# A change to a kernel

A Trainium2 kernel in raw Bass. Each change is traced through the code before it is run; then its result is given, and at the end why.

## The inputs

From the reference program:

~~~python
kernel_name = 'mk_adaln_d2_jaxref_r8_752c05'
~~~

The reference program's inputs, by name, type and shape:

~~~text
L0_attn_x: float32 [8, 512, 128]
L0_attn_in_proj_w: float32 [772, 128]
L0_attn_conv_w: float32 [512, 4]
L0_attn_conv_b: float32 [512]
L0_attn_dt_bias: float32 [4]
L0_attn_A_log: float32 [4]
L0_attn_D: float32 [4]
L0_attn_norm_w: float32 [256]
L0_attn_out_proj_w: float32 [128, 256]
L0_ffn_gate_w: float32 [8, 128]
L0_ffn_W1: float32 [8, 128, 128]
L0_ffn_b1: float32 [8, 128]
L0_ffn_W2: float32 [8, 128, 128]
L0_ffn_b2: float32 [8, 128]
L0_c: float32 [8, 128]
L0_wmod: float32 [128, 768]
L1_attn_Wq: float32 [128, 128]
L1_attn_bq: float32 [128]
L1_attn_Wk: float32 [128, 128]
L1_attn_bk: float32 [128]
L1_attn_Wv: float32 [128, 128]
L1_attn_bv: float32 [128]
L1_attn_Wo: float32 [128, 128]
L1_attn_bo: float32 [128]
L1_ffn_Wr: float32 [8, 128]
L1_ffn_br: float32 [8]
L1_ffn_W1: float32 [8, 512, 128]
L1_ffn_b1: float32 [8, 512]
L1_ffn_W2: float32 [8, 128, 512]
L1_ffn_b2: float32 [8, 128]
L1_ffn_gamma: float32 [128]
L1_ffn_beta: float32 [128]
L1_c: float32 [8, 128]
L1_wmod: float32 [128, 768]
~~~

## The kernel

This version passes the check below. Parts that the changes do not touch are left out, as marked.

~~~python
from contextlib import ExitStack
import concourse.bass as bass
from concourse import mybir
P = 128
F32 = mybir.dt.float32
F32R = mybir.dt.float32r
I32 = mybir.dt.int32
U32 = mybir.dt.uint32
ALU = mybir.AluOpType
ACT = mybir.ActivationFunctionType
AX = mybir.AxisListType
NB = 8
SEQ = 512
NC = SEQ // P
NT = NB * NC
D = 128
DI = 256
NH = 4
HD = DI // NH
NTAP = 4
NE = 8
FF = 512
NG = FF // P
EPS = 1e-5
CAP = int(1.25 * NB * SEQ / NE)
NTOK = NB * SEQ
REGION = NTOK + P
TILES = 2 * NTOK // P + NE
ROW = D + 4
class Chip:
    def __init__(self, nc, a, ctx):
        self.nc, self.a, self.ctx = nc, a, ctx
        self.bank = [ctx.enter_context(nc.psum_tensor(f"bank{i}", [P, 512], F32)) for i in range(8)]
        self.S = {}
        self.base = {}
        self.retired = []
        sb = lambda name, shape, dt=F32: ctx.enter_context(nc.sbuf_tensor(name, shape, dt))
# ... lines 38 to 43 left out
        self.mod = sb("mod", [P, 2, 6, NB])
        self.rows = sb("rows", [P, NB, 6, D])
        self.gate_rows = self.rows[:, :, 3:6, :].rearrange("p b k d -> p k b d")
        self.mod_rows = nc.dram_tensor("mod_rows", (NB, 6 * D), F32).ap()
        self.lg = sb("lg", [P, NT, NE])
# ... lines 49 to 53 left out
        self.queue = nc.dram_tensor("queue", (NE * REGION + NE * P, ROW), F32).ap()
        self.results = nc.dram_tensor("results", (2 * NTOK + 2 * NE * P, D), F32).ap()
# ... lines 56 to 60 left out
        self.br = sb("br", [P, NE])
    def expert_weights(self, ctx):
        sb = lambda name, shape: ctx.enter_context(self.nc.sbuf_tensor(name, shape, F32))
        self.w1 = sb("w1", [P, NE, FF + NG])
        self.w2 = sb("w2", [P, NE, NG, D])
        self.b2 = sb("b2", [P, NE, D])
        self.gamma, self.beta = sb("gamma", [P, D]), sb("beta", [P, D])
        self.gg, self.gb = sb("gg", [P, NB, D]), sb("gb", [P, NB, D])
    def sems(self, names, counting_on=()):
        for n in names:
            self.S[n] = self.ctx.enter_context(self.nc.semaphore(n))
        for n in counting_on:
            old, stands_at = self.retired.pop(0) if self.retired else (None, 0)
            self.S[n] = self.S[old] if old else self.ctx.enter_context(self.nc.semaphore(n))
            self.base[n] = stands_at
    def wait(self, e, name, n):
        if not isinstance(n, int) or n > 0:
            e.wait_ge(self.S[name], n + self.base[name] if name in self.base else n)
    def alone(self, e, s):
        if not isinstance(s, int):
            e.nop(nofuse=True)
def bc3(ap, n, m):
    return ap.rearrange("p (h o) -> p h o", o=1).broadcast_to([P, n, m])
def mixer(nc, k, a):
    x, h_all, ident, mod, lg, bank, S, rows = k.x, k.h_all, k.ident, k.mod, k.lg, k.bank, k.S, k.rows
    half_neg, eps, wait = k.half_neg, k.eps, k.wait
    RES_G, RES_B, GA0, GB0, GA1, GB1 = range(6)
    ROOT_EPS = 16.0 * EPS ** 0.5
    with ExitStack() as ctx:
        def sb(name, shape, dt=F32):
            return ctx.enter_context(nc.sbuf_tensor(name, shape, dt))
# ... lines 92 to 113 left out
        W = 2 * 6 * D
# ... lines 115 to 127 left out
        BEGIN, END = -2 * NC - 2, NT + 4
        chunk = lambda t: 0 <= t < NT
        def slots(body):
            for s in range(BEGIN, END):
                body(s, s // NC, s % NC)
# ... lines 133 to 157 left out
        def hv(ap):
            return ap.rearrange("p (h o) -> p h o", h=NH)
        def over_rows(ap, n):
            return ap.rearrange("p (o d) -> p o d", o=1).broadcast_to([P, n, D])
# ... lines 162 to 200 left out
            def body(s, b, c):
                if s == -7:
                    pool.wait_ge(S["w_in2"], 16 * 6)
                    for i in range(2):
                        ins = g_.tensor_scalar(wo[:, i, :], wo[:, i, :], norm_w[:, i:i + 1], None, ALU.mult)
                    ins.then_inc(S["set_pool"], 1)
                    for i in range(2):
                        ins = g_.tensor_tensor(diag_d[:, i, :], ident[:], d_bc[:, i * P:i * P + P], ALU.mult)
                    ins.then_inc(S["set_diag"], 1)
                t = s - 1
                if chunk(t) and t % NC in (1, 2):
                    wait(pool, "s_state", n_y(t))
                    wait(pool, "o_r", seventh["cum", t // NC] + 1)
                    wait(pool, "s_state", n_y(t))
                    at = (t % NC) * NH
                    g_.tensor_tensor(hv(state_d[:]), hv(state[:]), bc3(ctot[:, (t // NC) % 2, 1, at:at + NH], NH, HD), ALU.mult).then_inc(S["s_sd"], 1)
                if b + 1 < NB and c == 3 and b >= -1:
                    f = b + 1
                    pool.wait_ge(S[f"rows_in{f}"], 16)
                    pool.wait_ge(S["set_pool"], 2)
                    if f >= 2:
                        wait(pool, "o_w", seventh["out", NC * (f - 1) + 1] + 1)
                    g_.tensor_tensor(wo_g[:, f % 2], wo[:], over_rows(rows[:, f, GA0, :], 2), ALU.mult).then_inc(S["s_wog"], 1)
                t = s - 3
                if chunk(t):
                    wait(pool, "l2_ve", t + 1)
                    wait(pool, "l2_xn", t - 1)
                    g_.tensor_tensor(rs2[:, t % 2, :], ve2[:], half_neg[:, 0:1], ALU.pow).then_inc(S["l2_rs"], 1)
                t = s - 1
                if chunk(t):
                    wait(pool, "s_ss", t + 1)
                    wait(pool, "o_x", t - 1)
                    g_.tensor_tensor(rr[:, t % 2, :], ss[:, t % 2, :], half_neg[:, 0:1], ALU.pow).then_inc(S["s_rr"], 1)
                if b >= -1 and b + 1 < NB and c > 0:
                    f = b + 1
                    wait(pool, "l1_xn", f + 1)
                    if c == 1:
                        pool.wait_ge(S[f"rows_in{f}"], 16)
                        wait(pool, "res_x", f)
                        g_.tensor_tensor(rt[:], xn1[:, f % 2], over_rows(rows[:, f, RES_G, :], NC), ALU.mult).then_inc(S["res_1"], 1)
                    elif c == 2:
                        wait(pool, "res_1", f + 1)
                        g_.tensor_tensor(rt[:], rt[:], over_rows(rows[:, f, RES_B, :], NC), ALU.add).then_inc(S["res_2"], 1)
                    else:
                        wait(pool, "res_2", f + 1)
                        g_.tensor_tensor(x[:, f * NC:f * NC + NC, :], x[:, f * NC:f * NC + NC, :], rt[:], ALU.add).then_inc(S["res_x"], 1)
                g = b + 3
                if g < NB and c == 2:
                    wait(pool, "l1_ve", g + 1)
                    wait(pool, "l1_nm", g)
                    wait(pool, "l1_xn", g)
                    g_.tensor_tensor(rs1[:], ve1[:], half_neg[:], ALU.pow).then_inc(S["l1_rs"], 1)
# ... lines 253 to 262 left out
            def z_leaves(f, i):
                n = ring["z", f, i]
                wait(act, "f_mm", n + 1)
                wait(act, "d_raw", f)
                if f == 1:
                    wait(act, "w_mul", NTAP)
                if f >= 2:
                    wait(act, "s_yz", NC * (f - 2) + i + 1)
                ac.activation(dtr[:, i * NH:i * NH + NH], bank[n % 2][:, DI:DI + NH], ACT.Copy)
                ac.activation(zs[:, f % 2, i, :], bank[n % 2][:, 0:DI], ACT.Silu).then_inc(S["f_ev"], 1)
# ... lines 273 to 367 left out
        def _(dve):
            v = nc.vector
            n = [0]
            def step(ins):
                n[0] += 1
                ins.then_inc(S["c_gate"], 1)
                dve.wait_ge(S["c_gate"], n[0])
            def body(s, b, c):
# ... lines 376 to 435 left out
                    v.tensor_tensor(hv(xdt[:, s % 2, :]), hv(bank[2][:, 0:DI]), bc3(dt[:, q, c * NH:c * NH + NH], NH, HD), ALU.mult).then_inc(S["s_xdt"], 1)
# ... lines 437 to 535 left out
                if front and c == 1:
                    wait(dve, "d_ln", f + 1)
                    wait(dve, "s_xdt", NC * (f - 1) if f >= 1 else 0)
                    v.scalar_tensor_tensor(out=dt[:, f % 2, :], in0=dtw[:], scalar=0.0, in1=dtl[:], op0=ALU.max, op1=ALU.add).then_inc(S["d_dt"], 1)
                if chunk(t):
# ... lines 541 to 547 left out
                if chunk(s - 4):
                    wait(dve, "o_r", seventh["out", s] + 1)
                    v.max(mx[:, s % 2, :], lg[:, s - 4, :]).then_inc(S["r_mx"], 1)
                if chunk(t):
                    wait(dve, "l2_ag", t + 1)
# ... lines 553 to 559 left out
                if chunk(s - 4):
                    wait(dve, "r_mx", s - 3)
                    v.max_index(mi[:, s - 4, :], mx[:, s % 2, :], lg[:, s - 4, :]).then_inc(S["r_mi"], 1)
            slots(body)
            dve.wait_ge(S["r_mi"], NT)
# ... lines 565 to 573 left out
            def split3(dst, l_hi, l_lo, r_hi, r_lo, first, last):
                t_.matmul(dst, l_hi, r_hi, start=first, stop=False)
                t_.matmul(dst, l_lo, r_hi, start=False, stop=False)
                return t_.matmul(dst, l_hi, r_lo, start=False, stop=last)
            def z(f, i):
                n = ring["z", f, i]
                wait(pe, "f_ev", n - 1)
                wait(pe, "h_lo", f + 1)
                wait(pe, "w_lo", 1)
                at = slice(3 + i * P, 3 + i * P + P)
                split3(bank[n % 2][:, 0:DI + NH], h_hi[:, f % 2, at], h_lo[:, f % 2, at], wz_hi[:], wz_lo[:], True, True).then_inc(S["f_mm"], 1)
            def conv(f, c, taps):
                n = ring["conv", f, c]
                wait(pe, "f_ev", n - 1)
                wait(pe, "w_lo", NTAP + 1)
                for j in taps:
                    mm = split3(bank[n % 2][:], wc_hi[:, j, c * P:c * P + P], wc_lo[:, j, c * P:c * P + P],
                                h_hi[:, f % 2, j:j + SEQ], h_lo[:, f % 2, j:j + SEQ], j == 0, j == NTAP - 1)
                if taps[-1] == NTAP - 1:
                    mm.then_inc(S["f_mm"], 1)
# ... lines 594 to 707 left out
def l0_experts(nc, k, a):
    x, h_all, ones, lg, ix, bank, S = k.x, k.h_all, k.ones, k.lg, k.ix, k.bank, k.S
    wait, alone = k.wait, k.alone
    k.sems(("g_step", "g_cnt", "g_flag", "g_in", "g_sh", "g_exp", "g_comb", "g_hmm", "g_hev", "g_ymm", "g_acc", "g_gated", "g_x"))
    with ExitStack() as ctx:
        sb = lambda name, shape, dt=F32: ctx.enter_context(nc.sbuf_tensor(name, shape, dt))
# ... lines 714 to 719 left out
        def any_expert_kept(e):
            e.wait_ge(S["g_flag"], 1)
            return e.value_load(flag[0:1, 0:1], min_val=0, max_val=1) != 0
        @block.vector
        def _(dve):
            v = nc.vector
            n = [0]
            def step(ins):
                n[0] += 1
                ins.then_inc(S["g_step"], 1)
                dve.wait_ge(S["g_step"], n[0])
# ... lines 731 to 739 left out
            with dve.If(any_expert_kept(dve)):
                step(v.tensor_reduce(peak[:], lg[:], AX.X, ALU.max))
                v.tensor_tensor(ex[:], lg[:], bc3(peak[:], NT, NE), ALU.subtract).then_inc(S["g_sh"], 1)
                dve.wait_ge(S["g_exp"], 1)
                step(v.tensor_reduce(total[:], ex[:], AX.X, ALU.add))
# ... lines 745 to 767 left out
        def _(sp):
            with sp.If(any_expert_kept(sp)):
                for dst, key in ((w1, "g_w1"), (w2, "g_w2"), (b1, "g_b1"), (b2, "g_b2")):
                    sp.dma_start(dst[:], a[key]).then_inc(S["g_in"], 16)
                sp.wait_ge(S["g_in"], 64)
# ... lines 773 to 776 left out
                def sequence(b):
                    wait(pool, "g_acc", (b + 1) * NE * NC)
                    wait(pool, "g_x", b)
                    alone(pool, b)
                    for c in range(NC):
                        ins = g.tensor_tensor(gated[:, c, :], acc[:, 0, c, :], k.gate_rows[:, 0, b, :], ALU.mult)
                    ins.then_inc(S["g_gated"], 1)
                    wait(pool, "g_gated", b + 1)
                    alone(pool, b)
                    g.tensor_tensor(x[:, bass.ds(b * NC, NC), :], x[:, bass.ds(b * NC, NC), :], gated[:], ALU.add).then_inc(S["g_x"], 1)
# ... lines 787 to 790 left out
        def _(act):
            ac = nc.scalar
            with act.If(any_expert_kept(act)):
                act.wait_ge(S["g_sh"], 1)
                ac.activation(ex[:], ex[:], ACT.Exp).then_inc(S["g_exp"], 1)
                act.wait_ge(S["g_in"], 64)
                def sequence(b):
                    for e in range(NE):
                        wait(act, "g_hmm", b * NE + e + 1)
                        alone(act, b)
                        ac.activation(ht[:, e % 2, :], bank[e % 2][:], ACT.Relu, bias=b1[:, e:e + 1]).then_inc(S["g_hev"], 1)
                sequence(0)
                with act.Fori(1, NB) as b:
# ... lines 804 to 811 left out
                def hidden(b, e):
                    wait(pe, "g_hev", b * NE + e)
                    t_.matmul(bank[e % 2][:], w1[:, e, :], h_all[:, b, :], start=True, stop=True).then_inc(S["g_hmm"], 1)
                def sequence(b):
                    hidden(b, 0)
                    for e in range(NE):
                        wait(pe, "g_hev", b * NE + e + 1)
                        wait(pe, "g_acc", (b * NE + e) * NC)
                        for c in range(NC):
                            y = bank[4 + e % 2][:, c * P:c * P + P]
                            t_.matmul(y, ht[:, e % 2, c * P:c * P + P], w2[:, e, :], start=True, stop=False)
                            mm = t_.matmul(y, ones[0:1, :], b2[:, e, :], start=False, stop=True)
                        mm.then_inc(S["g_ymm"], 1)
                        if e + 1 < NE:
                            hidden(b, e + 1)
# ... lines 827 to 829 left out
def layer1(nc, k, a, out):
    x, h_all, ident, mod, ones, bank, S, w1, w2, b2, gg, gb = k.x, k.h_all, k.ident, k.mod, k.ones, k.bank, k.S, k.w1, k.w2, k.b2, k.gg, k.gb
    wait = k.wait
    UN = 8
    USED = 2 * NTOK // P + NE - 1
    k.sems(("l_in", "q_queued", "a_set", "e_step", "e_tab", "e_out")
           + tuple(f"tile_in{i}" for i in range(UN)) + tuple(f"y_out{i}" for i in range(UN)) + tuple(f"y_in{b}" for b in range(NB)),
           counting_on=("u_mm", "u_act", "u_dve", "v_gate", "a_stats", "a_mv", "a_ve", "a_rs", "a_nm", "a_xn",
            "sc_mm", "sc_max", "sc_exp", "p_t", "p_act", "p_dve", "p_rinv", "pv_mm", "x_new",
            "b_stats", "b_mv", "b_ve", "b_rs", "b_xn", "q_max", "q_at", "q_diff", "q_exp", "q_mask", "q_ms", "q_base",
            "q_rank", "q_mr", "q_pos", "q_wa", "q_w0", "q_w1", "f_cnt",
            "x_t", "x_ev", "w_cp", "h_mm", "ht_a", "ht_d", "y_mm", "y_ev", "y_sc",
            "t_sum", "f_stats", "f_mv", "f_ve", "f_rs", "f_nm", "f_n", "f_x", "f_gg", "f_g", "f_x2"))
    with ExitStack() as ctx:
        sb = lambda name, shape, dt=F32: ctx.enter_context(nc.sbuf_tensor(name, shape, dt))
        wq, wk, wv, wo = (k.attn_w[:, i, :] for i in range(4))
        wvT = sb("wvT", [P, P]); bvT = sb("bvT", [P, P]); wvo = sb("wvo", [P, D]); bvo = sb("bvo", [P, D]); bq = sb("bq", [P, 1])
        wvg = sb("wvg", [P, 2, D]); bvg = sb("bvg", [P, 2, D])
        st_a = sb("st_a", [P, NC, 6]); mv_a = sb("mv_a", [P, NC, 2]); ve_a = sb("ve_a", [P, NC]); rs_a = sb("rs_a", [P, NC]); nm_a = sb("nm_a", [P, NC])
# ... lines 849 to 860 left out
        lg4 = sb("lg4", [P, NC, NE]); top = sb("top", [P, NC, NE]); top_i = sb("top_i", [P, NC, NE], U32)
        ediff = sb("ediff", [P, NC]); eexp = sb("eexp", [P, NC]); wa = sb("wa", [P, NC])
        mk = sb("mk", [P, 2, 2, NC, NE]); ms = sb("ms", [P, NC, NE]); base = sb("base", [P, 2, NC + 1, NE])
        rk = sb("rk", [P, NC, NE]); mr = sb("mr", [P, 2, NC, NE]); pos = sb("pos", [P, NB, 2, NC], I32)
        row = sb("row", [P, NT, 2, ROW])
# ... lines 866 to 874 left out
        groups = [(s, 0, NC) for s in range(5)] + [(s, c, 2) for s in range(5, NB) for c in (0, 2)]
        ends_at = {s * NC + c + n - 1: g for g, (s, c, n) in enumerate(groups)}
        end_of = {g: m for m, g in ends_at.items()}
        groups_upto = lambda s: sum(1 for t, _, _ in groups if t <= s)
        BEGIN, END = -9, NT + 6
        chunk = lambda n: 0 <= n < NT
        seq = lambda s: 0 <= s < NB
        def slots(body):
            for m in range(BEGIN, END):
                body(m, m // NC, m % NC)
        use, acts, dves = {}, [0], [0]
        def used(key, reader):
            count = acts if reader == "u_act" else dves
            count[0] += 1
            use[key] = (len(use), reader, count[0])
        for m in range(BEGIN, END):
            b, c = m // NC, m % NC
            if c == 0 and seq(b + 1):
                used(("v", b + 1), "u_dve")
            if c == 1 and seq(b + 2):
                used(("h3", b + 2), "u_act")
            if c == 2 and seq(b + 2):
                used(("q", b + 2), "u_act")
            if c == 3 and seq(b + 2):
                used(("k", b + 2), "u_act")
            if m - 2 in ends_at:
                used(("h4", ends_at[m - 2]), "u_act")
            if m - 3 in ends_at:
                used(("lg", ends_at[m - 3]), "u_dve")
                used(("row", ends_at[m - 3]), "u_act")
            if m - 4 in ends_at:
                used(("rank", ends_at[m - 4]), "u_dve")
        by_number = {n: (reader, at) for n, reader, at in use.values()}
        bank_of = lambda key: bank[(1, 2, 4)[use[key][0] % 3]]
        def bank_free(pe, key):
            n = use[key][0]
            if n >= 3:
                wait(pe, *by_number[n - 3])
        def filled(e, key):
            wait(e, "u_mm", use[key][0] + 1)
        def read(e, key):
            wait(e, *use[key][1:])
        def over_chunks(ap, n=NC):
            return ap.rearrange("p (o d) -> p o d", o=1).broadcast_to([P, n, ap.shape[-1]])
        def expert(e, t):
            return e.value_load(tile_e[0:1, t:t + 1], min_val=0, max_val=NE - 1)
# ... lines 921 to 927 left out
            def starts_at(t):
                return sp.value_load(tile_at[0:1, t:t + 1], min_val=0, max_val=(NE * REGION + NE * P) - P)
# ... lines 930 to 949 left out
        def _(pool):
# ... lines 951 to 953 left out
            g.tensor_scalar(bq[:], k.attn_b[:, 0:1], 0.125, None, ALU.mult).then_inc(S["a_set"], 1)
            def scatter(q, j):
                s, c0, _ = groups[q]
                if j == 0:
                    wait(pool, "q_pos", q + 1)
                    wait(pool, "q_w1", q + 1)
                    read(pool, ("row", q))
                for i in range(2):
                    pool.indirect_dma_start(k.queue, bass.IndirectOffsetOnAxis(ap=pos[:, s, i, c0 + j:c0 + j + 1], axis=0),
                                            row[:, s * NC + c0 + j, i, :], None).then_inc(S["q_queued"], 16)
            def body(m, b, c):
                if m - 1 in ends_at:
                    q = ends_at[m - 1]
                    n = groups[q][2]
                    wait(pool, "b_ve", q + 1)
                    wait(pool, "b_xn", q)
                    g.tensor_tensor(rs_b[:, 0:n], ve_b[:, 0:n], k.half_neg[:, 0:n], ALU.pow).then_inc(S["b_rs"], 1)
                if c == 3 and seq(b + 3):
                    s = b + 3
                    wait(pool, "a_ve", s + 1)
                    wait(pool, "a_nm", s)
                    wait(pool, "a_xn", s)
                    g.tensor_tensor(rs_a[:], ve_a[:], k.half_neg[:], ALU.pow).then_inc(S["a_rs"], 1)
                for j in range(NC):
                    if m - 5 - j in ends_at and j < groups[ends_at[m - 5 - j]][2]:
                        scatter(ends_at[m - 5 - j], j)
            slots(body)
            for t in range(USED):
                c = t % UN
                wait(pool, "y_sc", t + 1)
                pool.indirect_dma_start(k.results, bass.IndirectOffsetOnAxis(ap=xg[:, c, D:D + 1].bitcast(I32), axis=0),
                                        yw[:, c, :], None).then_inc(S[f"y_out{c}"], 16)
                if t % UN == 1 and t // UN < NB:
                    i = t // UN
                    g.tensor_tensor(gg[:, i, :], k.gamma[:], k.gate_rows[:, 2, i, :], ALU.mult)
                    g.tensor_tensor(gb[:, i, :], k.beta[:], k.gate_rows[:, 2, i, :], ALU.mult).then_inc(S["f_gg"], 1)
                if t % UN == UN // 2 and t // UN < NB:
                    i = t // UN
                    wait(pool, "f_gg", i + 1)
                    g.tensor_tensor(x[:, i * NC:(i + 1) * NC, :], x[:, i * NC:(i + 1) * NC, :], over_chunks(gb[:, i, :]), ALU.add).then_inc(S["f_x"], 1)
            for b in range(NB):
                q = b % 2
# ... lines 996 to 1000 left out
        def _(act):
            ac = nc.scalar
            wait(act, "sc_mm", 2)
            ac.activation(wvT[:], bank[0][:, 0:P], ACT.Copy)
            ac.activation(bvT[:], bank[0][:, P:2 * P], ACT.Copy).then_inc(S["sc_exp"], 1)
            def body(m, b, c):
                n = m + 1
                if chunk(n) and n % 2:
                    wait(act, "p_t", n + 1)
                    wait(act, "pv_mm", n - 1)
                    ac.activation(pt[:, n % 3, :], bank[3][:], ACT.Copy).then_inc(S["p_act"], 1)
                n = m + 3
                if chunk(n):
                    wait(act, "sc_max", n + 1)
                    wait(act, "p_t", n - 2)
                    wait(act, "p_rinv", n - 3)
                    ac.activation(pr[:, n % 3, :], bank[5 + n % 2][:], ACT.Exp, bias=nmx[:, n % 2:n % 2 + 1], accum_out=sm[:, n % 4:n % 4 + 1]).then_inc(S["sc_exp"], 1)
                if c == 0 and seq(b + 2):
                    s = b + 2
                    wait(act, "a_nm", s + 1)
                    if s >= 1:
                        filled(act, ("h3", s - 1))
                    for i in range(NC):
                        ins = ac.activation(xn_a[:, i, :], x[:, s * NC + i, :], ACT.Identity, scale=rs_a[:, i:i + 1], bias=nm_a[:, i:i + 1])
                    ins.then_inc(S["a_xn"], 1)
                if c == 1 and seq(b + 2):
                    s = b + 2
                    filled(act, ("h3", s))
                    if s >= 2:
                        filled(act, ("v", s - 2))
                    ac.activation(h3[:, s % 2, :], bank_of(("h3", s))[:], ACT.Identity, scale=mod[:, 1, 1, s:s + 1], bias=mod[:, 1, 0, s:s + 1]).then_inc(S["u_act"], 1)
                if c == 2 and seq(b + 2):
                    s = b + 2
                    filled(act, ("q", s))
                    wait(act, "sc_mm", 2 + NC * (s - 1))
                    if s == 0:
                        wait(act, "a_set", 1)
                    ac.activation(qT[:, s % 2, :], bank_of(("q", s))[:], ACT.Identity, scale=0.125, bias=bq[:]).then_inc(S["u_act"], 1)
                if c == 3 and seq(b + 2):
                    s = b + 2
                    filled(act, ("k", s))
                    wait(act, "sc_mm", 2 + NC * (s - 1))
                    ac.activation(kT[:, s % 2, :], bank_of(("k", s))[:], ACT.Identity, bias=k.attn_b[:, 1:2]).then_inc(S["u_act"], 1)
                if m - 2 in ends_at:
                    q = ends_at[m - 2]
                    s, _, n = groups[q]
                    filled(act, ("h4", q))
                    if q >= 2:
                        filled(act, ("row", q - 2))
                    ac.activation(h4[:, q % 2, 0:n * P], bank_of(("h4", q))[:, 0:n * P], ACT.Identity, scale=mod[:, 1, 4, s:s + 1], bias=mod[:, 1, 3, s:s + 1]).then_inc(S["u_act"], 1)
                if m - 3 in ends_at:
                    q = ends_at[m - 3]
                    s, c0, n = groups[q]
                    wait(act, "q_diff", q + 1)
                    wait(act, "q_w1", q)
                    ac.activation(eexp[:, 0:n], ediff[:, 0:n], ACT.Exp).then_inc(S["q_exp"], 1)
                    filled(act, ("row", q))
                    src = bank_of(("row", q))[:, 0:n * P].rearrange("p (c d) -> p c d", c=n)
                    ac.activation(row[:, s * NC + c0:s * NC + c0 + n, 0, 0:D], src, ACT.Copy)
                    ac.activation(row[:, s * NC + c0:s * NC + c0 + n, 1, 0:D], src, ACT.Copy).then_inc(S["u_act"], 1)
            slots(body)
            def turn(t):
                wait(act, "x_t", t + 1)
                wait(act, "h_mm", 2 * (t - 1))
                ac.activation(xt[:, t % 2, :], bank[t % 2][:, 0:P], ACT.Copy).then_inc(S["x_ev"], 1)
            def weigh(t):
                c = t % UN
                wait(act, "y_ev", t + 1)
                wait(act, f"y_out{c}", 16 * (t // UN))
                ac.activation(yw[:, c, :], ys[:, c, :], ACT.Copy, scale=xg[:, c, D + 1:D + 2]).then_inc(S["y_sc"], 1)
            turn(0)
            turn(1)
            for t in range(-1, USED):
# ... lines 1074 to 1078 left out
                if t + 1 < USED:
# ... lines 1080 to 1082 left out
                    for g in range(NG // 2):
                        ac.activation(ht[:, p, g * P:g * P + P], bank[2 + p][:, g * P:g * P + P], ACT.Relu,
                                      bias=wc[:, p, FF + g:FF + g + 1]).then_inc(S["ht_a"], 1)
            weigh(USED - 1)
            for b in range(NB):
# ... lines 1088 to 1091 left out
                for c in range(NC):
                    ac.activation(nn[:, q, c, :], bank[b % 4][:, c * P:c * P + P], ACT.Identity,
                                  scale=rs[:, q, c:c + 1], bias=nm[:, q, c:c + 1]).then_inc(S["f_n"], 1)
        @block.vector
        def _(dve):
            v = nc.vector
            n_step = [0]
            def step(ins):
                n_step[0] += 1
                ins.then_inc(S["e_step"], 1)
                dve.wait_ge(S["e_step"], n_step[0])
            v.tensor_copy(row[:, :, :, D:D + 1].bitcast(I32), k.dest[:].rearrange("p t (i o) -> p t i o", o=1))
            def body(m, b, c):
# ... lines 1105 to 1122 left out
                    if s >= 2:
                        read(dve, ("v", s - 2))
                    v.tensor_tensor(wvg[:, s % 2, :], wvo[:], k.gate_rows[:, 1, s, :], ALU.mult)
                    v.tensor_tensor(bvg[:, s % 2, :], bvo[:], k.gate_rows[:, 1, s, :], ALU.mult).then_inc(S["v_gate"], 1)
                n = m + 3
                if chunk(n):
                    wait(dve, "sc_mm", n + 3)
                    wait(dve, "sc_exp", n)
                    v.tensor_reduce(nmx[:, n % 2:n % 2 + 1], bank[5 + n % 2][:], AX.X, ALU.max, negate=True).then_inc(S["sc_max"], 1)
                if m - 5 in ends_at:
                    q = ends_at[m - 5]
                    s, c0, n = groups[q]
                    filled(dve, ("rank", q))
                    v.tensor_tensor(rk[:, 0:n], bank_of(("rank", q))[:, 0:n * NE].rearrange("p (c e) -> p c e", c=n), over_chunks(k.starts[:], n), ALU.add).then_inc(S["u_dve"], 1)
                    read(dve, ("rank", q))
                    for i in range(2):
                        ins = v.tensor_tensor(mr[:, i, 0:n], mk[:, q % 2, i, 0:n], rk[:, 0:n], ALU.mult)
                    ins.then_inc(S["q_mr"], 1)
                n = m
                if chunk(n):
                    wait(dve, "sc_exp", n + 2)
                    wait(dve, "x_new", n - 1)
                    v.reciprocal(rinv[:, n % 2:n % 2 + 1], sm[:, n % 4:n % 4 + 1]).then_inc(S["p_rinv"], 1)
                if m - 5 in ends_at:
                    wait(dve, "q_mr", q + 1)
                    with nc.allow_low_precision(reason="whole numbers below 2 ** 24"):
                        v.tensor_reduce(pos[:, s, :, c0:c0 + groups[q][2]], mr[:, :, 0:groups[q][2]], AX.X, ALU.add).then_inc(S["q_pos"], 1)
                if chunk(n):
                    wait(dve, "p_rinv", n + 1)
                    wait(dve, "pv_mm", n + 2)
                    v.scalar_tensor_tensor(out=x[:, n, :], in0=bank[0][:, 0:D], scalar=rinv[:, n % 2:n % 2 + 1],
                                           in1=x[:, n, :], op0=ALU.mult, op1=ALU.add).then_inc(S["x_new"], 1)
                    wait(dve, "x_new", n + 1)
                    wait(dve, "b_mv", n - 1)
                    v.bn_stats(st_b[:, n % 2, :], x[:, n, :]).then_inc(S["b_stats"], 1)
                if c == 0 and seq(b + 1):
                    s = b + 1
# ... lines 1160 to 1162 left out
                    v.tensor_tensor(vv[:, s % 2], bank_of(("v", s))[:].rearrange("p (c d) -> p c d", c=NC), over_chunks(bvg[:, s % 2, :]),
                                    ALU.add).then_inc(S["u_dve"], 1)
                if chunk(n):
                    s = n // NC
                    wait(dve, "b_stats", n + 1)
                    if s >= 2:
                        wait(dve, "b_xn", groups_upto(s - 2))
                    wait(dve, "b_rs", ends_at[n] if n in ends_at else 0)
                    v.bn_aggr(mv_b[:, s % 2, n % NC, :], st_b[:, n % 2, :]).then_inc(S["b_mv"], 1)
                if m in ends_at:
                    q = ends_at[m]
                    s, c0, n = groups[q]
                    wait(dve, "b_mv", m + 1)
                    v.tensor_scalar(ve_b[:, 0:n], mv_b[:, s % 2, c0:c0 + n].rearrange("p c t -> p (c t)")[:, 1::2], EPS, None, ALU.add).then_inc(S["b_ve"], 1)
                if c == 3 and seq(b + 3):
                    s = b + 3
# ... lines 1179 to 1188 left out
                if m - 1 in ends_at:
                    q = ends_at[m - 1]
                    s, c0, n = groups[q]
                    wait(dve, "b_rs", q + 1)
                    if q >= 1:
                        filled(dve, ("h4", q - 1))
                    for i in range(n):
                        ins = v.tensor_scalar(xn_b[:, i, :], x[:, s * NC + c0 + i, :], mv_b[:, s % 2, c0 + i, 0:1], rs_b[:, i:i + 1], ALU.subtract, ALU.mult)
                    ins.then_inc(S["b_xn"], 1)
                if m - 3 in ends_at:
                    q = ends_at[m - 3]
                    s, c0, n = groups[q]
                    at, done = s * NC + c0, s * NC + c0 + n
                    filled(dve, ("lg", q))
                    v.tensor_tensor(lg4[:, 0:n], bank_of(("lg", q))[:, 0:n * NE].rearrange("p (c e) -> p c e", c=n), over_chunks(k.br[:], n), ALU.add).then_inc(S["u_dve"], 1)
                    read(dve, ("lg", q))
                    for i in range(n):
                        v.max(top[:, i, :], lg4[:, i, :]).then_inc(S["q_max"], 1)
                    wait(dve, "q_max", done)
                    wait(dve, "q_exp", q)
                    v.tensor_tensor(ediff[:, 0:n].rearrange("p (c o) -> p c o", o=1), top[:, 0:n, 1:2], top[:, 0:n, 0:1], ALU.subtract).then_inc(S["q_diff"], 1)
                    for i in range(n):
                        v.max_index(top_i[:, i, :], top[:, i, :], lg4[:, i, :]).then_inc(S["q_at"], 1)
                    wait(dve, "q_at", done)
                    if q >= 2:
                        wait(dve, "q_mr", q - 1)
                    for i in range(2):
                        v.tensor_tensor(mk[:, q % 2, i, 0:n], top_i[:, 0:n, i:i + 1].broadcast_to([P, n, NE]), over_chunks(k.iota[:], n), ALU.is_equal).then_inc(S["q_mask"], 1)
                    wait(dve, "q_mask", 2 * (q + 1))
                    if q >= 1:
                        filled(dve, ("rank", q - 1))
                    v.tensor_tensor(ms[:, 0:n], mk[:, q % 2, 0, 0:n], mk[:, q % 2, 1, 0:n], ALU.add).then_inc(S["q_ms"], 1)
                    wait(dve, "q_ms", q + 1)
                    if q == 0:
                        dve.wait_ge(S["a_set"], 1)
                    for i in range(n):
                        wait(dve, "q_base", at + i)
                        v.tensor_tensor(base[:, q % 2, i + 1, :] if i + 1 < n else base[:, (q + 1) % 2, 0, :], base[:, q % 2, i, :], ms[:, i, :], ALU.add).then_inc(S["q_base"], 1)
                    wait(dve, "q_exp", q + 1)
                    v.tensor_scalar(wa[:, 0:n], eexp[:, 0:n], 1.0, None, ALU.add).then_inc(S["q_wa"], 1)
                    wait(dve, "q_wa", q + 1)
                    v.reciprocal(row[:, at:done, 0, D + 1], wa[:, 0:n]).then_inc(S["q_w0"], 1)
                    wait(dve, "q_w0", q + 1)
                    v.tensor_tensor(row[:, at:done, 1, D + 1], row[:, at:done, 0, D + 1], eexp[:, 0:n], ALU.mult).then_inc(S["q_w1"], 1)
            slots(body)
            tile_rows = k.tile_rows
# ... lines 1235 to 1252 left out
            def bring(t):
                p = t % 2
                e = expert(dve, t)
                wait(dve, "h_mm", 2 * (t - 1))
                wait(dve, "ht_a", (NG // 2) * (t - 1))
                wait(dve, "ht_d", (NG // 2) * (t - 1))
                v.tensor_copy(wc[:, p, :], w1[:, e, :]).then_inc(S["w_cp"], 1)
# ... lines 1260 to 1278 left out
            def stats(b):
                q = b % 2
                wait(dve, "t_sum", b + 1)
                wait(dve, "f_rs", b - 1)
                for c in range(NC):
                    v.bn_stats(st[:, q, c, :], bank[b % 4][:, c * P:c * P + P]).then_inc(S["f_stats"], 1)
                wait(dve, "f_stats", NC * (b + 1))
                for c in range(NC):
                    v.bn_aggr(mv[:, q, c, :], st[:, q, c, :]).then_inc(S["f_mv"], 1)
                wait(dve, "f_mv", NC * (b + 1))
                v.tensor_scalar(ve[:, q, :], mv[:, q].rearrange("p c t -> p (c t)")[:, 1::2], EPS, None, ALU.add).then_inc(S["f_ve"], 1)
            def shift(b):
                q = b % 2
                wait(dve, "f_rs", b + 1)
                wait(dve, "f_mv", NC * (b + 1))
                wait(dve, "f_n", NC * (b - 1))
                v.scalar_tensor_tensor(out=nm[:, q, :], in0=mv[:, q].rearrange("p c t -> p (c t)")[:, 0::2], scalar=-1.0, in1=rs[:, q, :],
                                       op0=ALU.mult, op1=ALU.mult).then_inc(S["f_nm"], 1)
            def join(b):
                q = b % 2
                wait(dve, "f_n", NC * (b + 1))
                wait(dve, "f_gg", NB)
                v.tensor_tensor(ng[:, q], nn[:, q], over_chunks(gg[:, b, :]), ALU.mult).then_inc(S["f_g"], 1)
                wait(dve, "f_g", b + 1)
                wait(dve, "f_x", NB)
                v.tensor_tensor(x[:, b * NC:(b + 1) * NC, :], x[:, b * NC:(b + 1) * NC, :], ng[:, q], ALU.add).then_inc(S["f_x2"], 1)
# ... lines 1305 to 1313 left out
        def _(pe):
# ... lines 1315 to 1317 left out
            def turned(s):
                bank_free(pe, ("h3", s))
                wait(pe, "a_xn", s + 1)
                for i in range(NC):
                    mm = t_.transpose(bank_of(("h3", s))[:, i * P:i * P + P], xn_a[:, i, :], ident[:])
                mm.then_inc(S["u_mm"], 1)
            def query(s):
                bank_free(pe, ("q", s))
                read(pe, ("h3", s))
                t_.matmul(bank_of(("q", s))[:], wq, h3[:, s % 2, :], start=True, stop=True).then_inc(S["u_mm"], 1)
            def key(s):
                bank_free(pe, ("k", s))
                t_.matmul(bank_of(("k", s))[:], wk, h3[:, s % 2, :], start=True, stop=True).then_inc(S["u_mm"], 1)
            def value(s):
                bank_free(pe, ("v", s))
                wait(pe, "v_gate", s + 1)
                for i in range(NC):
                    mm = t_.matmul(bank_of(("v", s))[:, i * P:i * P + P], h3[:, s % 2, i * P:i * P + P], wvg[:, s % 2, :], start=True, stop=True)
                mm.then_inc(S["u_mm"], 1)
            def scores(n):
                s, i = n // NC, n % NC
                wait(pe, "sc_exp", n)
                if i == 0:
                    read(pe, ("q", s))
                    read(pe, ("k", s))
                t_.matmul(bank[5 + n % 2][:], qT[:, s % 2, i * P:i * P + P], kT[:, s % 2, :], start=True, stop=True).then_inc(S["sc_mm"], 1)
            def turn_p(n):
                wait(pe, "sc_exp", n + 2)
                wait(pe, "p_act" if n % 2 else "p_dve", n // 2)
                for i in range(NC):
                    mm = t_.transpose(bank[3 if n % 2 else 7][:, i * P:i * P + P], pr[:, n % 3, i * P:i * P + P], ident[:])
                mm.then_inc(S["p_t"], 1)
            def attend(n):
                s = n // NC
                wait(pe, "p_act" if n % 2 else "p_dve", n // 2 + 1)
                wait(pe, "x_new", n)
                read(pe, ("v", s))
                for i in range(NC):
                    mm = t_.matmul(bank[0][:, 0:D], pt[:, n % 3, i * P:i * P + P], vv[:, s % 2, i, :], start=(i == 0), stop=(i == NC - 1))
                mm.then_inc(S["pv_mm"], 1)
            def hidden_rows(q):
                n = groups[q][2]
                bank_free(pe, ("h4", q))
                wait(pe, "b_xn", q + 1)
                for i in range(n):
                    mm = t_.transpose(bank_of(("h4", q))[:, i * P:i * P + P], xn_b[:, i, :], ident[:])
                mm.then_inc(S["u_mm"], 1)
            def logits(q):
                bank_free(pe, ("lg", q))
                read(pe, ("h4", q))
                for i in range(groups[q][2]):
                    mm = t_.matmul(bank_of(("lg", q))[:, i * NE:i * NE + NE], h4[:, q % 2, i * P:i * P + P], k.wr[:], start=True, stop=True)
                mm.then_inc(S["u_mm"], 1)
            def rows_back(q):
                bank_free(pe, ("row", q))
                for i in range(groups[q][2]):
                    mm = t_.transpose(bank_of(("row", q))[:, i * P:i * P + P], h4[:, q % 2, i * P:i * P + P], ident[:])
                mm.then_inc(S["u_mm"], 1)
            def ranks(q):
                n = groups[q][2]
                bank_free(pe, ("rank", q))
                wait(pe, "q_ms", q + 1)
                to = bank_of(("rank", q))[:, 0:n * NE]
                t_.matmul(to, k.tri[:], ms[:, 0:n].rearrange("p c e -> p (c e)"), start=True, stop=False)
                wait(pe, "q_base", end_of[q])
                t_.matmul(to, ones[:], base[:, q % 2, 0:n].rearrange("p c e -> p (c e)"), start=False, stop=True).then_inc(S["u_mm"], 1)
            wait(pe, "sc_exp", 1)
            t_.matmul(bank[4][:, 0:D], wvT[:], wo, start=True, stop=True)
            t_.matmul(bank[4][:, D:2 * D], bvT[:], wo, start=True, stop=True).then_inc(S["pv_mm"], 1)
            def body(m, b, c):
                if m == BEGIN + 1:
                    wait(pe, "f_cnt", 1)
                if chunk(m + 1):
                    turn_p(m + 1)
                if chunk(m + 3):
                    scores(m + 3)
                if chunk(m):
                    attend(m)
                if c == 0 and seq(b + 1):
                    value(b + 1)
                if c == 1 and seq(b + 2):
                    turned(b + 2)
                if c == 2 and seq(b + 2):
                    query(b + 2)
                if c == 3 and seq(b + 2):
                    key(b + 2)
                if m - 2 in ends_at:
                    hidden_rows(ends_at[m - 2])
                if m - 3 in ends_at:
                    logits(ends_at[m - 3])
                    rows_back(ends_at[m - 3])
                if m - 4 in ends_at:
                    ranks(ends_at[m - 4])
            slots(body)
            wait(pe, "q_base", NT)
            wait(pe, "x_new", NT)
            t_.matmul(bank[0][:, 0:NE], ones[:], base[:, len(groups) % 2, 0, :], start=True, stop=True).then_inc(S["q_rank"], 1)
            pe.wait_ge(S["e_tab"], 1)
            def turn(t):
                c = t % UN
                wait(pe, f"tile_in{c}", 16 * (t // UN + 1))
                wait(pe, "x_ev", t - 1)
                t_.transpose(bank[t % 2][:, 0:P], xg[:, c, 0:D], ident[:]).then_inc(S["x_t"], 1)
            def inner(t):
                p = t % 2
                wait(pe, "x_ev", t + 1)
                wait(pe, "w_cp", t + 1)
                wait(pe, "ht_a", (NG // 2) * (t - 1))
                wait(pe, "ht_d", (NG // 2) * (t - 1))
                for g in range(NG):
                    mm = t_.matmul(bank[(2 if g < NG // 2 else 6) + p][:, g * P:g * P + P], wc[:, p, g * P:g * P + P], xt[:, p, :], start=True, stop=True)
                    if g % 2:
                        mm.then_inc(S["h_mm"], 1)
# ... lines 1431 to 1455 left out
def build_program(nc, a, out):
    with ExitStack() as ctx:
        k = Chip(nc, a, ctx)
        mixer(nc, k, a)
        l0_experts(nc, k, a)
        with ExitStack() as weights:
            k.expert_weights(weights)
            layer1(nc, k, a, out)
def _layouts(i):
# ... lines 1465 to 1480 left out
    return {
# ... lines 1482 to 1489 left out
        "a_log": rep(np.tile(i["L0_attn_A_log"], NC)),
# ... lines 1491 to 1494 left out
        "ident": eye, "ident4": f(np.tile(eye, (1, NC))), "sel": f(sel.reshape(16, 16 * P)), "sel127": sel127,
# ... lines 1496 to 1513 left out
def kernel(**inputs):
# ... lines 1515 to 1520 left out
    for name, v in _layouts({n: _np.asarray(v) for n, v in inputs.items()}).items():
        arrays["in_" + name] = v
        args[name] = nc.dram_tensor("in_" + name, v.shape, _mybir.dt.from_np(v.dtype), kind="ExternalInput").ap()
    out = nc.dram_tensor("out_x", (NB, SEQ, D), F32, kind="ExternalOutput").ap()
# ... lines 1525 to 1528 left out
~~~

## The check

Each version is built for the chip and then run in the instruction-level simulator with its race detector on. The run must end, and the outputs must be finite and agree with the reference within bounds. A version can fail by a data race, a semaphore race, a deadlock, NaN or inf, wrong values, a read of memory that it has not written, or a refusal by the build. The simulator fills memory that was never written with NaN and refuses most reads of bytes that still belong to an earlier tile.

## Change 1, to the kernel above

~~~diff
--- before.py
+++ after.py
@@ -889,6 +889,10 @@
             use[key] = (len(use), reader, count[0])
         for m in range(BEGIN, END):
             b, c = m // NC, m % NC
+            if m - 4 in ends_at:
+                used(("rank", ends_at[m - 4]), "u_dve")
+            if m - 2 in ends_at:
+                used(("h4", ends_at[m - 2]), "u_act")
             if c == 0 and seq(b + 1):
                 used(("v", b + 1), "u_dve")
             if c == 1 and seq(b + 2):
@@ -898,12 +902,8 @@
             if c == 3 and seq(b + 2):
                 used(("k", b + 2), "u_act")
             if m - 2 in ends_at:
-                used(("h4", ends_at[m - 2]), "u_act")
-            if m - 3 in ends_at:
-                used(("lg", ends_at[m - 3]), "u_dve")
-                used(("row", ends_at[m - 3]), "u_act")
-            if m - 4 in ends_at:
-                used(("rank", ends_at[m - 4]), "u_dve")
+                used(("lg", ends_at[m - 2]), "u_dve")
+                used(("row", ends_at[m - 2]), "u_act")
         by_number = {n: (reader, at) for n, reader, at in use.values()}
         bank_of = lambda key: bank[(1, 2, 4)[use[key][0] % 3]]
         def bank_free(pe, key):
@@ -975,8 +975,8 @@
                     wait(pool, "a_xn", s)
                     g.tensor_tensor(rs_a[:], ve_a[:], k.half_neg[:], ALU.pow).then_inc(S["a_rs"], 1)
                 for j in range(NC):
-                    if m - 5 - j in ends_at and j < groups[ends_at[m - 5 - j]][2]:
-                        scatter(ends_at[m - 5 - j], j)
+                    if m - 4 - j in ends_at and j < groups[ends_at[m - 4 - j]][2]:
+                        scatter(ends_at[m - 4 - j], j)
             slots(body)
             for t in range(USED):
                 c = t % UN
@@ -1009,6 +1009,13 @@
                     wait(act, "p_t", n + 1)
                     wait(act, "pv_mm", n - 1)
                     ac.activation(pt[:, n % 3, :], bank[3][:], ACT.Copy).then_inc(S["p_act"], 1)
+                if m - 2 in ends_at:
+                    q = ends_at[m - 2]
+                    s, _, n = groups[q]
+                    filled(act, ("h4", q))
+                    if q >= 2:
+                        filled(act, ("row", q - 2))
+                    ac.activation(h4[:, q % 2, 0:n * P], bank_of(("h4", q))[:, 0:n * P], ACT.Identity, scale=mod[:, 1, 4, s:s + 1], bias=mod[:, 1, 3, s:s + 1]).then_inc(S["u_act"], 1)
                 n = m + 3
                 if chunk(n):
                     wait(act, "sc_max", n + 1)
@@ -1043,21 +1050,17 @@
                     ac.activation(kT[:, s % 2, :], bank_of(("k", s))[:], ACT.Identity, bias=k.attn_b[:, 1:2]).then_inc(S["u_act"], 1)
                 if m - 2 in ends_at:
                     q = ends_at[m - 2]
-                    s, _, n = groups[q]
-                    filled(act, ("h4", q))
-                    if q >= 2:
-                        filled(act, ("row", q - 2))
-                    ac.activation(h4[:, q % 2, 0:n * P], bank_of(("h4", q))[:, 0:n * P], ACT.Identity, scale=mod[:, 1, 4, s:s + 1], bias=mod[:, 1, 3, s:s + 1]).then_inc(S["u_act"], 1)
-                if m - 3 in ends_at:
-                    q = ends_at[m - 3]
                     s, c0, n = groups[q]
-                    wait(act, "q_diff", q + 1)
-                    wait(act, "q_w1", q)
-                    ac.activation(eexp[:, 0:n], ediff[:, 0:n], ACT.Exp).then_inc(S["q_exp"], 1)
                     filled(act, ("row", q))
                     src = bank_of(("row", q))[:, 0:n * P].rearrange("p (c d) -> p c d", c=n)
                     ac.activation(row[:, s * NC + c0:s * NC + c0 + n, 0, 0:D], src, ACT.Copy)
                     ac.activation(row[:, s * NC + c0:s * NC + c0 + n, 1, 0:D], src, ACT.Copy).then_inc(S["u_act"], 1)
+                if m - 3 in ends_at:
+                    q = ends_at[m - 3]
+                    n = groups[q][2]
+                    wait(act, "q_diff", q + 1)
+                    wait(act, "q_w1", q)
+                    ac.activation(eexp[:, 0:n], ediff[:, 0:n], ACT.Exp).then_inc(S["q_exp"], 1)
             slots(body)
             def turn(t):
                 wait(act, "x_t", t + 1)
@@ -1129,8 +1132,8 @@
                     wait(dve, "sc_mm", n + 3)
                     wait(dve, "sc_exp", n)
                     v.tensor_reduce(nmx[:, n % 2:n % 2 + 1], bank[5 + n % 2][:], AX.X, ALU.max, negate=True).then_inc(S["sc_max"], 1)
-                if m - 5 in ends_at:
-                    q = ends_at[m - 5]
+                if m - 4 in ends_at:
+                    q = ends_at[m - 4]
                     s, c0, n = groups[q]
                     filled(dve, ("rank", q))
                     v.tensor_tensor(rk[:, 0:n], bank_of(("rank", q))[:, 0:n * NE].rearrange("p (c e) -> p c e", c=n), over_chunks(k.starts[:], n), ALU.add).then_inc(S["u_dve"], 1)
@@ -1143,7 +1146,7 @@
                     wait(dve, "sc_exp", n + 2)
                     wait(dve, "x_new", n - 1)
                     v.reciprocal(rinv[:, n % 2:n % 2 + 1], sm[:, n % 4:n % 4 + 1]).then_inc(S["p_rinv"], 1)
-                if m - 5 in ends_at:
+                if m - 4 in ends_at:
                     wait(dve, "q_mr", q + 1)
                     with nc.allow_low_precision(reason="whole numbers below 2 ** 24"):
                         v.tensor_reduce(pos[:, s, :, c0:c0 + groups[q][2]], mr[:, :, 0:groups[q][2]], AX.X, ALU.add).then_inc(S["q_pos"], 1)
@@ -1389,6 +1392,10 @@
                     wait(pe, "f_cnt", 1)
                 if chunk(m + 1):
                     turn_p(m + 1)
+                if m - 4 in ends_at:
+                    ranks(ends_at[m - 4])
+                if m - 2 in ends_at:
+                    hidden_rows(ends_at[m - 2])
                 if chunk(m + 3):
                     scores(m + 3)
                 if chunk(m):
@@ -1402,12 +1409,8 @@
                 if c == 3 and seq(b + 2):
                     key(b + 2)
                 if m - 2 in ends_at:
-                    hidden_rows(ends_at[m - 2])
-                if m - 3 in ends_at:
-                    logits(ends_at[m - 3])
-                    rows_back(ends_at[m - 3])
-                if m - 4 in ends_at:
-                    ranks(ends_at[m - 4])
+                    logits(ends_at[m - 2])
+                    rows_back(ends_at[m - 2])
             slots(body)
             wait(pe, "q_base", NT)
             wait(pe, "x_new", NT)
~~~

### Trace

1. The diff, in order.
   - Use table: per slot the order becomes rank (`m - 4`), h4 (`m - 2`), v/h3/q/k, lg and row (`m - 2`, formerly `m - 3`). This sets the numbers behind banks 1, 2, 4 and the `u_mm`, `u_act`, `u_dve` targets.
   - Pool: `scatter` starts one slot earlier (`m - 4 - j`).
   - Act: the h4 evacuation moves ahead of the exp. The row copies move to `m - 2`. The `eexp` exp stays at `m - 3`, after the row copies.
   - DVE: rank add, `mr` and `pos` move from `m - 5` to `m - 4`. The block that reads lg is not in the diff and stays at `m - 3`.
   - PE: `ranks` and `hidden_rows` go after `turn_p`; `logits` and `rows_back` go to `m - 2`, at the end of the slot.

2. Group ends. `groups` gives five whole sequences ending at 3, 7, 11, 15, 19, then pairs ending at 21, 23, 25, 27, 29, 31, which are q = 5..10.

3. Does PE issue in table order? At slot m, PE runs ranks(m-4), hidden_rows(m-2), then value/turned/query/key by c, then logits and rows_back (m-2). The table lists rank, h4, v/h3/q/k, lg, row. The `u_mm` numbers therefore agree with the issue order.

4. Does Act raise `u_act` in table order? At slot m it does h4(m-2), then h3, q or k by c, then row(m-2). The table has the same order. At slot 23 that is h4_5, k7, row_5 in both. The `u_act` targets agree.

5. Does DVE raise `u_dve` in table order? In its body the three increments come as rank at `m - 4`, v at `c == 0 and seq(b + 1)`, then lg at `m - 3`. The table counts lg at `m - 2`, one slot sooner. Agreement thus needs no rank and no v in slot e+3 ahead of the lg of a group ending at e.
   - Rank in slot e+3 would need a group ending at e-1. The ends are at least 2 apart, so there is none.
   - v in slot e+3 needs (e+3) % 4 == 0, so e % 4 == 1. For e = 3, 7, 11, 15, 19 the slot is 6, 10, 14, 18, 22, with c = 2: agreement.
   - For e = 21 the slot is 24, with b = 6, c = 0 and `seq(7)` true: v7 is there.
   - For e = 25 the slot is 28, b = 7, `seq(8)` false. For e = 29 the slot is 32, b = 8, no v.
   Exactly one group, q = 5, is left with a question.

6. The numbers for it. Before slot 23 finishes, `u_dve` has counted v0..v6 (7), lg0..lg4 (5) and rank0..rank4 (5, rank4 being in slot 23), 17 in all. The table then gives lg5 count 18 (slot 23) and v7 count 19 (slot 24). DVE in slot 24 executes the v7 add of `v.tensor_tensor(vv[:, s % 2], ...)` first and raises `u_dve` to 18; the lg5 add raises it to 19. The two targets are swapped relative to the increments. The base offset of the counting semaphore shifts both alike.

7. What does the swap leave unordered? In the q = 5 block:
   `v.tensor_tensor(lg4[:, 0:n], ...).then_inc(S["u_dve"], 1)`
   `read(dve, ("lg", q))`
   `v.max(top[:, i, :], lg4[:, i, :])`
   The read waits for 18, which v7's add already supplied. The lg5 add is the 19th. So the first `v.max` may start while the `lg4` write is still in flight. Could another wait stand in? Between the add and the `v.max` loop there is only this `read`. `filled(dve, ("lg", q))` stands before the add and concerns PE. `wait(dve, "q_max", done)` comes after the max. Nothing orders the `lg4` write with its read on the same engine. The Trainium skill's page on VectorE performance modes says the DRAIN does not make a same-engine read-after-write safe, and reports stale reads without a semaphore or an intervening op. This is an unordered pair in every run, since no schedule makes target 18 mean the lg5 add.

8. Does the swap hurt PE too? Use order around it is k7, lg5, row5, v7, rank5, h4_6, lg6. rank5 is three uses after lg5, and its `bank_free` waits for 18. It also waits `q_ms` at 6, which DVE raises only after the later q = 5 steps, behind the `q_max` and `q_at` waits. Those stand after the lg4 add on an in-order queue, so this place is shielded in practice, though not by `u_dve`. lg6 needs v7's 19, raised by the lg5 add, which follows v7: late but reachable. `attend(28)` waits for 19 likewise. No cycle arises from these.

9. Does any moved block hang before slot 24? ranks(q) in PE slot e+4 needs `q_ms` and `q_base` from DVE slot e+3. Those need `q_exp` from Act slot e+3, which needs scores(e+6), issued by PE in slot e+3. All are earlier on PE. hidden_rows in slot e+2 needs `b_xn` from DVE slot e+1, whose score is from PE slot e+1. logits_5 at the end of PE slot 23 needs rank4's read in DVE slot 23; before it DVE needs scores(26), which PE issues earlier in slot 23. row5 needs h4_5 on Act, issued ahead of that slot's exp. These chains advance.

10. Early bank reuse, middle trip. From slot 5: h4_0, h3_3, lg0, row0, q3, rank0, k3, v3, h4_1. rank0 waits for lg0 (DVE slot 6), k3 for row0, h4_1 for rank0 (DVE slot 7). Each count is right there, because the DVE order agrees before e = 21.

11. The Pool and DVE moves. `scatter(q, 0)` in slot e+4 waits `q_pos` at q+1, raised by DVE slot e+4, `q_w1`, and `read(pool, ("row", q))`. The row writes are covered by `u_act`. In DVE slot m, `q` set by the first `m - 4` block survives to the second, as only `n` is reassigned between them. `mk[q % 2]` reuse still waits `q_mr` at q-1. `ms` reuse still waits `filled` of rank q-1. These accesses stay covered.

12. Weighing. The earlier slots and the other moves hold; no hang or missing write was found. The q = 5 group at slot 24 has v7 and lg5 counted in the wrong order, so `v.max` reads `lg4` under a wait that v7 satisfies. That is met in every run, and the race detector should report it before any value is compared. The forecast is a data race on `lg4`; stale logits giving wrong routing would be its secondary effect.

Verdict before the run: it fails with a data race (chance of passing: 4 in 100).

### Result

The version failed with a data race.

~~~text
RaceCondition: Single-core race (core 0)
READ(lg4) without proper synchronization with prior op WRITE(lg4) which is DVE instruction #1051, but this READ is only synchronized with DVE instructions through #1047.
Prior Instruction I-9781 : DVE TensorTensor wait:S[s_xmm]>=85 out=[dt.float32@lg4_set:[[32, 128], [1, 16]]] in=[dt.float32@bank2_set:[[512, 128], [1, 16]], dt.float32@br_set:[[8, 128], [0, 2], [1, 8]]] op=AluOpType.add  update:S[s_xdt]++1
Current Instruction I-9783 : DVE Max wait:S[s_xdt]>=50 out=[dt.float32@top_set:[[32, 128], [1, 8]]] in=[dt.float32@lg4_set:[[32, 128], [1, 8]]]  update:S[s_xdw]++1
~~~

## Trying a fix

Steps 5 to 7 found it: group 5's `v.max` waits for `s_xdt` 50, base 32 plus target 18, which v7 already supplies, while the `lg4` add makes 51. The table must number lg at `m - 2` for banks, but count its `u_dve` at `m - 3`.

~~~diff
--- before.py
+++ after.py
@@ -903,6 +903,10 @@
                 used(("k", b + 2), "u_act")
             if m - 2 in ends_at:
-                used(("lg", ends_at[m - 2]), "u_dve")
+                use[("lg", ends_at[m - 2])] = (len(use), "u_dve", 0)
                 used(("row", ends_at[m - 2]), "u_act")
+            if m - 3 in ends_at:
+                dves[0] += 1
+                lg_key = ("lg", ends_at[m - 3])
+                use[lg_key] = (use[lg_key][0], "u_dve", dves[0])
         by_number = {n: (reader, at) for n, reader, at in use.values()}
         bank_of = lambda key: bank[(1, 2, 4)[use[key][0] % 3]]
~~~

The counts now follow DVE's order rank, v, lg in each slot: v7 is 18 and lg5 is 19, so `v.max` waits for its own add. PE's bank order is unchanged, and every placeholder is replaced before `by_number` is built. rank5 now waits for 19 in PE slot 25, after DVE slot 24 has what it needs. The remaining risk is a fault elsewhere in the moved work, hidden because the run stopped at this race. Chance of passing: 90 in 100.

The patched version passed the check.

The pass confirms that separating lg's use number from its `u_dve` count cures the race; the patched version was not run on a chip. No wait is added and no moved block goes back, so nothing of the change is given up. The base of 32 in the first try is inferred from 50 less 18, since the retiring lines are left out.

## Why change 1 failed

A target from the table means a given add only if the table counts `u_dve` increments in the order in which the DVE raises them. That follows from the code: one semaphore counts rank, v and lg adds alike. Before the change lg was numbered at `m - 3`, after v of the same slot, which is the DVE's order.

A chip would be exposed too: the first `v.max` follows the add with no other DVE operation between.

The trace in hindsight. Steps 5 to 7 decided it, and they hold.

Step 9 is false where it says of `q_ms` and `q_base` "Those need `q_exp` from Act slot e+3". Before them, in the group's own block, the DVE's only wait on `q_exp` is `wait(dve, "q_exp", q)`, which the preceding group's exp meets. The wait for q + 1 comes later, before `q_wa`. The no-hang conclusion is unaffected.

The other counts of the failing version recompute correctly, including rank5's target 18 and lg6's 19 in step 8. The first run stopped at the race and could not settle the later slots. The patched version ran through them with the moved blocks in place, and no second fault showed.

To carry over. When a shared counting semaphore gets its targets from a table and a block's place in the table or in the engine's body is moved, list the engine's increments in issue order and compare them with the table over every group, the irregular later ones included. One increment of another kind falling between the block's two places is enough to let a wait pass early.
